# A change to a kernel

A Trainium2 kernel in raw Bass. Each change is traced through the code before it is run; then its result is given, and at the end why.

## The kernel

This version passes the check below. Parts that the changes do not touch are left out, as marked.

~~~python
from contextlib import ExitStack
import numpy as np
import concourse.bass as bass
from concourse import mybir
F32 = mybir.dt.float32
F16 = mybir.dt.float16
I32 = mybir.dt.int32
ALU = mybir.AluOpType
ACT = mybir.ActivationFunctionType
AX = mybir.AxisListType
P = 128
N_NODES = 3125
D = 256
# ... lines 14 to 16 left out
NT = -(-N_NODES // P)
NP = NT * P
LAST = N_NODES - (NT - 1) * P
REL_ROW = -(-LAST // 32) * 32
EROWS = 80
ECOLS = N_EDGES // EROWS
BLOCK = 125
KB = ECOLS // BLOCK
# ... lines 25 to 43 left out
BANK = 512
# ... lines 45 to 52 left out
def max_tiles(experts):
    return 2 * NP // P + experts
# ... lines 55 to 62 left out
        def sem(name):
            self.held.append(self.nc.alloc_semaphore(tag + name))
            return self.held[-1]
# ... lines 66 to 68 left out
def tile_loop(engine, step, n=2, ahead=0, behind=0):
    first = max(1, -(-behind // n))
    whole = (NT - ahead) // n
    for t in range(first * n):
        step(t // n, t % n)
    with engine.Fori(first, whole) as k:
        for b in range(n):
            step(k, b)
    for t in range(whole * n, NT):
        step(t // n, t % n)
def past(t):
    return isinstance(t, int) and t >= NT
def early(t):
    return isinstance(t, int) and t < 0
def rows(t):
    return bass.ds(t * P, P)
def used_rows(t, whole=False):
    return slice(0, REL_ROW) if isinstance(t, int) and t == NT - 1 and not whole else slice(0, P)
def tile_of(a, t):
    return a[:, bass.ds(t, 1), :].rearrange("p a d -> p (a d)")
# ... lines 89 to 94 left out
def build_counts(nc, ins, cst, dr):
    with ExitStack() as ctx:
        sb = lambda n, s, d=F32: ctx.enter_context(nc.sbuf_tensor(n, s, d))
        sem = cst.semaphores.stage("graph_")
        pb = lambda n: ctx.enter_context(nc.psum_tensor(n, [P, BANK], F32))
# ... lines 100 to 115 left out
        first = sb("first", [EROWS, KB])
        block_no, block_i = sb("block_no", [P, WG]), sb("block_i", [P, WG], I32)
        inside, begin, begin_i = sb("inside", [P, WG]), sb("begin", [P, WG]), sb("begin_i", [P, WG], I32)
        key_row, key_place, key_rel, key_node = (sb(f"key_{n}", [P, NWIN], F16) for n in ("row", "place", "rel", "node"))
# ... lines 120 to 125 left out
        zeros = sb("zeros", [P, D])
# ... lines 127 to 137 left out
        consts, slow_consts, zeroed, filled = sem("consts"), sem("slow_consts"), sem("zeroed"), sem("filled")
        beyond_ready, counted, block_ready, begin_ready = (sem("beyond_ready"), sem("counted"), sem("block_ready"),
                                                           sem("begin_ready"))
# ... lines 141 to 162 left out
        with nc.Block() as block:
            @block.sync
            def _(sp):
# ... lines 166 to 171 left out
                sp.wait_ge(zeroed, 1)
                load_layer(sp, ins, cst, 0)
                for g in range(WG):
# ... lines 175 to 183 stand in the diff
                    out, pattern, base=base, channel_multiplier=step, allow_small_or_imprecise_dtypes=True)
                nc.gpsimd.memset(tail[:], TAG + (NOWHERE << 16)).then_inc(padded, 1)
                iota(base[:], [[WIN, NWIN]])
                iota(limit[:], [[WIN * P, WG]], step=WIN)
# ... lines 188 to 192 left out
                iota(row_no[:], [[1, P], [0, SUB]])
                iota(place_no[:], [[1, PLACES], [0, SUB]]).then_inc(consts, 1)
# ... lines 195 to 197 left out
                for g in range(WG):
                    pool.indirect_dma_start(rows_at[:, g, :], None, blocks, bass.IndirectOffsetOnAxis(
                        ap=block_i[:, g:g + 1], axis=0)).then_inc(rows_loaded[g], 16)
                for g in range(WG):
                    if g < 2:
                        pool.wait_ge(begin_ready, g + 1)
                    pool.indirect_dma_start(edges[:, g, :], None, dr.packed, bass.IndirectOffsetOnAxis(
                        ap=begin_i[:, g:g + 1], axis=0)).then_inc(edges_loaded[g], 16)
# ... lines 206 to 220 left out
                iota(cell_no[:], [[1, SLOW_S * SLOW_N]]).then_inc(slow_consts, 1)
                pool.wait_ge(bank_done, ALL_MOVED)
                nc.gpsimd.memset(cst.counts[:, :, STEPS * WSTEP * WIN:NP], 0.0).then_inc(padded, 1)
            @block.vector
            def _(dve):
                shr, shl, both, either = (ALU.logical_shift_right, ALU.logical_shift_left, ALU.bitwise_and, ALU.bitwise_or)
                nc.vector.memset(zeros[:], 0.0).then_inc(zeroed, 1)
# ... lines 228 to 327 left out
                edge, node, tile_no, rel, row, u, low_u, key, node_key, tile_off = (x.bitcast(F32) for x in words_of[0:10])
# ... lines 329 to 334 left out
                def slow_step(block, t, c, k):
# ... lines 336 to 381 left out
                    nc.vector.tensor_scalar(is_cell_rel[:, 0:N_REL], cell_no[here, 0:N_REL], rel, None, ALU.is_equal).then_inc(slow_hot, 1)
# ... lines 383 to 390 left out
                dve.sem_inc(slow_finished, 1)
# ... lines 392 to 400 left out
            def _(pe):
# ... lines 402 to 446 left out
                nc.tensor.matmul(ps_small[:, MISSED_COL:MISSED_COL + 1], cst.ones[:], missed[:, 0:1], start=True, stop=True,
                                 skip_group_check=True).then_inc(summed, 1)
# ... lines 449 to 457 left out
                def slow_step(block, t, c, k):
                    pe.wait_ge(slow_hot, k + 1)
                    nc.tensor.matmul(ps[0][:, 0:SLOW_S * SLOW_N], is_cell_row, is_cell, start=True, stop=True, skip_group_check=True)
                    nc.tensor.matmul(ps[1][REST_ROWS, 0:SLOW_N], is_cell_rel, is_cell_node, start=True, stop=True,
                                     skip_group_check=True).then_inc(slow_done, 1)
# ... lines 463 to 502 left out
def project(nc, ins, cst, dr, layer, source, parts):
    norm = layer == 0
    with ExitStack() as ctx:
        tag = f"proj{layer}_"
        sb = lambda n, s, d=F32: ctx.enter_context(nc.sbuf_tensor(tag + n, s, d))
        sem = cst.semaphores.stage(tag)
        weights, bias, w_loaded = cst.layer_weights, cst.layer_bias, cst.layer_loaded
        w_count = 16 * LAYER_LOADS * (layer + 1)
        B = 4
        h = [sb(f"h{b}", [P, D]) for b in range(B)]
        hn = [sb(f"hn{b}", [P, D]) for b in range(2)] if norm else h
        hT = [sb(f"hT{b}", [P, KD, P]) for b in range(2)]
        rest = [sb(f"rest{b}", [P, D]) for b in range(2)]
# ... lines 516 to 525 left out
        loop = lambda engine, step, ahead=3: tile_loop(engine, step, n=B, ahead=ahead, behind=2)
        with nc.Block() as block:
            @block.sync
            def _(sp):
                def load(t, b):
                    sp.dma_start(h[b][:], source[rows(t), :]).then_inc(h_loaded[b], 16)
# ... lines 532 to 634 left out
def aggregate(nc, ins, cst, dr, tag, parts, target, relu=False, residual=None, relations=False, mixture=None,
              next_layer=None):
    with ExitStack() as ctx:
        sb = lambda n, s, d=F32: ctx.enter_context(nc.sbuf_tensor(tag + n, s, d))
        pair = lambda n, s, d=F32: [sb(f"{n}{b}", s, d) for b in range(2)]
        bank = lambda n, s: [ctx.enter_context(nc.psum_tensor(tag + f"{n}{b}", s, F32)) for b in range(2)]
        sem = cst.semaphores.stage(tag)
        own, total, out = pair("own", [P, D]), pair("total", [P, D]), pair("out", [P, D])
        ps = bank("ps", [P, 2 * D])
        loaded = [sem(f"loaded{b}") for b in range(2)]
        stored = [sem(f"stored{b}") for b in range(2)]
        summed, taken, ready = sem("summed"), sem("taken"), sem("ready")
        if mixture is not None:
            E, router, router_bias, gamma, beta, logit = mixture
# ... lines 649 to 656 left out
            normed, turned, xT_ready, scored, logit_ready = (sem("normed"), sem("turned"), sem("xT_ready"),
                                                             sem("scored"), sem("logit_ready"))
        per_tile = 1 + (residual is not None)
        loop = lambda engine, step: tile_loop(engine, step, ahead=2, behind=3 if mixture is not None else 0)
        with nc.Block() as block:
            @block.sync
            def _(sp):
                def load(t, b):
                    sp.dma_start(own[b][:], dr.own[rows(t), :]).then_inc(loaded[b], 16)
                    if residual is not None:
                        sp.dma_start(before[b][:], residual[rows(t), :]).then_inc(loaded[b], 16)
# ... lines 668 to 695 left out
            def _(pe):
# ... lines 697 to 701 left out
                def score(u, b):
                    pe.wait_ge(w_loaded, 64)
                    pe.wait_ge(xT_ready, u + 1)
# ... lines 705 to 709 left out
                def step(k, b):
                    t = k * 2 + b
                    if not at_start(k):
                        pe.wait_ge(taken, t - 1)
# ... lines 714 to 729 left out
            def _(act):
                def copy_turned(u, b):
                    act.wait_ge(turned, u + 1)
                    nc.scalar.copy(xT[b][:], ps_t[b][:]).then_inc(xT_ready, 1)
# ... lines 734 to 746 left out
            def _(dve):
                def token(u, b, stores):
# ... lines 749 to 758 left out
                def keep_logit(u, b):
                    dve.wait_ge(scored, u + 1)
                    nc.vector.tensor_tensor(tile_of(logit, u), ps_l[b][:, 0:E], bias[:], ALU.add).then_inc(logit_ready, 1)
                def step(k, b):
# ... lines 763 to 768 left out
                    if relations:
                        nc.vector.scalar_tensor_tensor(out[b][:], ps[b][:, D:2 * D], 1.0 / LO_SCALE, total[b][:],
                                                       ALU.mult, ALU.add).then_inc(taken, 1)
                        return
                    nc.vector.scalar_tensor_tensor(total[b][:], ps[b][:, D:2 * D], 1.0 / LO_SCALE, total[b][:],
                                                   ALU.mult, ALU.add).then_inc(taken, 1)
                    dve.drain()
                    dve.wait_ge(loaded[b], (k + 1) * (16 * per_tile))
# ... lines 777 to 784 left out
                    last.then_inc(ready, 1)
# ... lines 786 to 797 left out
                if mixture is not None:
                    dve.sem_inc(logit_ready, 2)
# ... lines 800 to 804 left out
def score_rows(nc, cst, dr, tag, x, stats, E, router, router_bias, tokens, logit, beta):
    with ExitStack() as ctx:
        sb = lambda n, s, d=F32: ctx.enter_context(nc.sbuf_tensor(tag + n, s, d))
        bank = lambda n, s: [ctx.enter_context(nc.psum_tensor(tag + f"{n}{b}", s, F32)) for b in range(2)]
        sem = cst.semaphores.stage(tag)
        weights, bias = sb("router", [P, KD, E]), sb("bias", [P, E])
        dev, inv = sb("dev", [P, NT]), sb("inv", [P, NT])
        B = 4
# ... lines 813 to 818 left out
        turned, xT_ready, scored, logit_ready = sem("turned"), sem("xT_ready"), sem("scored"), sem("logit_ready")
        loop = lambda engine, step: tile_loop(engine, step, n=B, behind=B)
        with nc.Block() as block:
            @block.sync
            def _(sp):
# ... lines 824 to 826 left out
                def step(k, b):
                    t = k * B + b
                    sp.wait_ge(kept, t + 1)
                    sp.dma_start(dr.tokens[rows(t), :], tile_of(tokens, t)).then_inc(stored, 16)
# ... lines 831 to 833 left out
            def _(pe):
                pe.wait_ge(w_loaded, 32)
                def score(u, b):
                    pe.wait_ge(xT_ready, u + 1)
# ... lines 838 to 853 left out
            def _(act):
                nc.scalar.preload_act_table(ACT.Sqrt)
                nc.scalar.activation(dev[:], stats[:, :, 1], ACT.Sqrt, bias=cst.eps[:]).then_inc(std_ready, 1)
                def step(k, b):
                    t = k * B + b
                    act.wait_ge(turned, t + 1)
                    nc.scalar.copy(xT[b % 2][:], ps_t[b % 2][:]).then_inc(xT_ready, 1)
                    nc.scalar.copy(tile_of(tokens, t), xn[b][:]).then_inc(kept, 1)
                loop(act, step)
            @block.vector
            def _(dve):
                dve.sem_inc(logit_ready, 2)
# ... lines 866 to 869 left out
                def keep_logit(u, b):
                    dve.wait_ge(scored, u + 1)
                    nc.vector.tensor_tensor(tile_of(logit, u), ps_l[b][:, 0:E], bias[:], ALU.add).then_inc(logit_ready, 1)
                def step(k, b):
# ... lines 874 to 877 left out
                    nc.vector.tensor_scalar(xn[b][:], tile_of(x, t), stats[:, bass.ds(t, 1), 0], inv[:, bass.ds(t, 1)],
                                            ALU.subtract, ALU.mult).then_inc(normed, 1)
# ... lines 880 to 892 left out
def route(nc, cst, dr, tag, E, logit, plan, expert_weights):
    with ExitStack() as ctx:
        sb = lambda n, s, d=F32: ctx.enter_context(nc.sbuf_tensor(tag + n, s, d))
        sem = cst.semaphores.stage(tag)
        pb = lambda n, s: ctx.enter_context(nc.psum_tensor(tag + n, s, F32))
        MT = plan.token.shape[1]
        BITS = P.bit_length() - 1
        HALF = NP // 2
# ... lines 901 to 905 left out
        chosen = [sb(f"chosen{c}", [P, NT, E]) for c in range(2)]
        either = sb("either", [P, NT, E])
        ratio = sb("ratio", [P, NT])
        sums = sb("sums", [P, E, NT])
        upto = sb("upto", [P, E, NT])
        tiles = sb("tiles", [P, E])
        tiles_i = sb("tiles_i", [P, E], I32)
        ends = sb("ends", [P, E])
        ones = sb("ones_e", [P, E])
        base = sb("base", [P, E])
        slot = either
        slot_f = [sb(f"slot_f{c}", [P, NT]) for c in range(2)]
        slot_part = [[sb(f"slot_part{c}_{i}", [P, NT], I32) for i in range(2)] for c in range(2)]
        slot_at = [[sb(f"slot_at{c}_{i}", [P, NT], F16) for i in range(2)] for c in range(2)]
# ... lines 920 to 927 stand in the diff
        token_ready = sem("token_ready")
        with nc.Block() as block:
            @block.sync
# ... lines 931 to 941 left out
            def _(pe):
                pe.wait_ge(picked, 1)
                flat = either[:].rearrange("p t e -> p (t e)")
                nc.tensor.matmul(ps_rank[:, 0:NT * E], cst.before[:], flat, start=True, stop=True)
                nc.tensor.matmul(ps_sum[:, 0:NT * E], cst.ones[:], flat, start=True, stop=True).then_inc(ranked, 1)
# ... lines 947 to 954 stand in the diff
                dve.wait_ge(consts, 1)
                wide = lambda a: a.unsqueeze(2).to_broadcast([P, NT, E])
                for c in range(2):
                    nc.vector.tensor_reduce(top[c][:], logit[:], AX.X, ALU.max)
                    dve.drain()
                    nc.vector.tensor_tensor(key[:], logit[:], wide(top[c][:]), ALU.is_equal)
                    dve.drain()
                    nc.vector.scalar_tensor_tensor(key[:], key[:], -100.0, expert_no[:], ALU.mult, ALU.add)
# ... lines 963 to 965 left out
                    nc.vector.tensor_tensor(chosen[c][:], key[:], wide(least[:]), ALU.is_equal)
# ... lines 967 to 970 left out
                nc.vector.tensor_tensor(either[:], chosen[0][:], chosen[1][:], ALU.add).then_inc(picked, 1)
# ... lines 972 to 999 left out
                to_all = lambda a, n: a.unsqueeze(1).to_broadcast([P, n, NT])
                dve.wait_ge(numbered, 1)
                for c in range(2):
                    nc.vector.tensor_tensor(key[:], slot[:], chosen[c][:], ALU.mult)
# ... lines 1004 to 1006 left out
                    nc.vector.tensor_copy(plan.slot[c][:], slot_f[c][:])
                    dve.drain()
                    nc.vector.tensor_scalar(slot_part[c][0][:], plan.slot[c][:], P - 1, None, ALU.bitwise_and)
                    nc.vector.tensor_scalar(slot_part[c][1][:], plan.slot[c][:], BITS, None, ALU.logical_shift_right)
                    dve.drain()
                    for i in range(2):
                        nc.vector.tensor_copy(slot_at[c][i][:], slot_part[c][i][:])
# ... lines 1014 to 1023 stand in the diff
                nc.vector.tensor_scalar(least[:], ratio[:], 1.0, None, ALU.add)
                dve.drain()
                nc.vector.reciprocal(plan.weight[0][:], least[:])
# ... lines 1027 to 1033 stand in the diff
                                                                         allow_small_or_imprecise_dtypes=True)
                iota(expert_no[:], [[0, NT], [1, E]], 0)
                nc.gpsimd.memset(ones[:], 1.0)
                nc.gpsimd.memset(first_of[:], 1.0)
# ... lines 1038 to 1043 stand in the diff
                    pool.indirect_dma_start(expert_weights.fetched[b][:], None, dr.tokens, bass.IndirectOffsetOnAxis(
                        ap=plan.token[:, b:b + 1], axis=0)).then_inc(expert_weights.fetch_done[b], 16)
def open_experts(ctx, nc, cst, tag, experts, w1, w2, b1, buffers):
    weights = Weights()
    sb = lambda n, s: ctx.enter_context(nc.sbuf_tensor(tag + n, s, F32))
    sem = cst.semaphores.stage(tag)
    weights.up = [sb(f"up{b}", [P, KD, HID]) for b in range(buffers)]
    weights.down = [sb(f"down{b}", [P, KH, D]) for b in range(buffers)]
    weights.b1, weights.b1_rows, weights.b1_loaded = b1, sb("b1_rows", [experts * KH, P]), sem("b1_loaded")
    weights.fetched, weights.fetch_done = [sb(f"fetched{b}", [P, D]) for b in range(2)], [sem(f"fetch_done{b}") for b in range(2)]
    weights.loaded = [sem(f"w_loaded{b}") for b in range(buffers)]
    weights.w1, weights.w2, weights.buffers, weights.experts = w1, w2, buffers, experts
    return weights
def load_expert(sp, weights, e, b):
    sp.dma_start(weights.up[b][:], weights.w1[bass.ds(e, 1)].rearrange("a (k p) h -> p (a k) h", p=P)).then_inc(
        weights.loaded[b], 16)
    sp.dma_start(weights.down[b][:], weights.w2[bass.ds(e, 1)].rearrange("a (k p) d -> p (a k) d", p=P)).then_inc(
        weights.loaded[b], 16)
def run_experts(nc, cst, dr, tag, weights, b2, function, plan):
    with ExitStack() as ctx:
        sb = lambda n, s, d=F32: ctx.enter_context(nc.sbuf_tensor(tag + n, s, d))
        sem = cst.semaphores.stage(tag)
        pb = lambda n, s: ctx.enter_context(nc.psum_tensor(tag + n, s, F32))
        E, B = weights.experts, weights.buffers
        up, down, w_loaded = weights.up, weights.down, weights.loaded
        b1_rows, b1_loaded = weights.b1_rows, weights.b1_loaded
        b1_col = sb("b1_col", [P, E * KH])
        b2_all = sb("b2_all", [P, E, D])
# ... lines 1072 to 1087 stand in the diff
                plan.bounds[0:1, bass.ds(e, 1), :].rearrange("p e c -> p (e c)"), engines=[engine.engine],
                min_val=0, max_val=most)
            return start, nc.s_assert_within(end, 1, most, skip_runtime_bounds_check_because="an expert has a tile")
        def expert_loop(engine, step):
            with engine.Fori(0, E // B) as k:
                for b in range(B):
                    step(k * B + b, k, b, *bounds(engine, k * B + b))
# ... lines 1095 to 1132 stand in the diff
                nc.tensor.transpose(ps_b[:, 0:E * KH], b1_rows[:], cst.ident[0:E * KH, 0:E * KH]).then_inc(b1_turned, 1)
                def turn(q):
                    pe.wait_ge(x_ready, q + 1)
                    for c in range(KD):
                        last = nc.tensor.transpose(ps_x[:, c, :], x[:, c * P:(c + 1) * P], cst.ident[:])
                    last.then_inc(x_turned, 1)
                turn(0)
                def step(e, k, b, start, end):
                    with pe.Fori(start, end) as q:
                        pe.wait_ge(w_loaded[b], k * 32 + 32)
                        pe.wait_ge(xT_ready, q + 1)
# ... lines 1144 to 1149 left out
                        pe.wait_ge(y_ready, q + 1)
                        for c in range(KH):
                            if c % 2 == 0:
                                pe.wait_ge(hT_ready, q * KH + (c + 2))
                            last = nc.tensor.matmul(ps_y[:, 0:D], hT[:, c, :], down[b][:, c, :],
# ... lines 1155 to 1160 stand in the diff
                act.wait_ge(b1_turned, 1)
                nc.scalar.copy(b1_col[:], ps_b[:, 0:E * KH])
                act.drain()
                def step(e, k, b, start, end):
                    with act.Fori(start, end) as q:
                        for c in range(KH):
                            act.wait_ge(h_ready, q * KH + (c + 1))
                            nc.scalar.activation(hT[:, c, :], ps_h[c][:, 0:P], function,
                                                 bias=b1_col[:, bass.ds(e * KH + c, 1)]).then_inc(hT_ready, 1)
                expert_loop(act, step)
            @block.vector
            def _(dve):
                dve.sem_inc(y_ready, 1)
                dve.wait_ge(x_turned, 2)
                nc.vector.tensor_copy(xT[:], ps_x[:]).then_inc(xT_ready, 1)
                dve.wait_ge(b2_loaded, 16)
                def step(e, k, b, start, end):
                    with dve.Fori(start, end) as q:
                        dve.wait_ge(x_turned, q + 3)
# ... lines 1180 to 1188 stand in the diff
    with ExitStack() as ctx:
        sb = lambda n, s, d=F32: ctx.enter_context(nc.sbuf_tensor(tag + n, s, d))
        pair = lambda n, s, d=F32: [sb(f"{n}{b}", s, d) for b in range(2)]
        sem = cst.semaphores.stage(tag)
        B = 4
        y = [[sb(f"y{b}_{c}", [P, D]) for c in range(2)] for b in range(B)]
        mixed, out, small = pair("mixed", [P, D]), pair("out", [P, D]), pair("small", [P, 10])
        got = [sem(f"got{b}") for b in range(B)]
        stored = [sem(f"stored{b}") for b in range(2)]
        var_ready, std_ready, taken = sem("var_ready"), sem("std_ready"), sem("taken")
        begun, inverted = sem("begun"), sem("inverted")
        if final:
# ... lines 1201 to 1208 stand in the diff
            vectors = sb("vectors", [P, D])
            v_loaded, cleared = sem("v_loaded"), sem("cleared")
            v_hi_ready, v_rest_ready = sem("v_hi_ready"), sem("v_rest_ready")
        loop = lambda engine, step: tile_loop(engine, step, n=B, ahead=2, behind=2)
        buffer = lambda k, b: (k * 2 + b // 2, b % 2)
        with nc.Block() as block:
            @block.sync
            def _(sp):
# ... lines 1217 to 1244 stand in the diff
                    sp.wait_ge(stored[b], 16 * uses(b))
                    if not final:
                        sp.wait_ge(hn_stored[b], 16 * uses(b))
            @block.gpsimd
# ... lines 1249 to 1265 stand in the diff
                def split(u, b):
                    act.wait_ge(normed, u + 1)
                    live = used_rows(u)
                    nc.scalar.copy(tile_of(parts, u)[live, 0:D], hn[b % 2][live, :]).then_inc(hi_ready, 1)
                def low(u, b):
                    act.wait_ge(rest_ready, u + 1)
                    live = used_rows(u)
                    nc.scalar.activation(tile_of(parts, u)[live, D:2 * D], rest[b % 2][live, :], ACT.Copy,
# ... lines 1274 to 1295 left out
            def _(dve):
                if final:
                    dve.wait_ge(w_loaded, 16)
                def norm_of(u, use, b):
                    mean, inv = small[b][:, 6:7], small[b][:, 9:10]
                    if final:
                        nc.vector.scalar_tensor_tensor(normal[b][:], mixed[b][:], mean, scale[:], ALU.subtract,
                                                       ALU.mult).then_inc(centred, 1)
                    else:
                        if not early(u - 2):
                            dve.wait_ge(hn_stored[b], use * 16)
                        nc.vector.tensor_scalar(hn[b][:], out[b][:], mean, inv, ALU.subtract, ALU.mult).then_inc(normed, 1)
# ... lines 1308 to 1310 left out
                def last_of(u, use, b):
                    if not early(u - 2):
                        dve.wait_ge(stored[b], use * 16)
                    nc.vector.scalar_tensor_tensor(out[b][:], normal[b][:], small[b][:, 9:10], tile_of(base, u), ALU.mult,
                                                   ALU.add).then_inc(ready, 1)
                def remain(u, b):
# ... lines 1317 to 1319 left out
                    nc.vector.tensor_tensor(rest[b][:], hn[b][:], tile_of(parts, u)[:, 0:D], ALU.subtract).then_inc(rest_ready, 1)
                def step(k, b):
                    t = k * B + b
# ... lines 1323 to 1334 stand in the diff
                        inverse_of(t - 1, before_d)
                        if final:
                            norm_of(t - 1, before_use, before_d)
                    whole = mixed if final else out
                    if not final and not early(t - 2):
                        dve.wait_ge(stored[d], use * 16)
                    dve.wait_ge(begun, t + 1)
                    nc.vector.scalar_tensor_tensor(whole[d][:], y[b][1][:], plan.weight[1][:, bass.ds(t, 1)], mixed[d][:],
                                                   ALU.mult, ALU.add).then_inc(taken, 1)
                    if behind:
# ... lines 1345 to 1350 left out
                    dve.wait_ge(taken, t + 1)
# ... lines 1352 to 1357 left out
                u, use, d = NT - 1, (NT - 1) // 2, (NT - 1) % 2
# ... lines 1359 to 1373 left out
def gru(nc, ins, cst, dr, sums, states, source, result, stats):
    G = 3 * D
    GC = G // P
    with ExitStack() as ctx:
        sb = lambda n, s, d=F32: ctx.enter_context(nc.sbuf_tensor("gru_" + n, s, d))
        sem = cst.semaphores.stage("gru_")
        pb = lambda n, s: ctx.enter_context(nc.psum_tensor("gru_" + n, s, F32))
        B = 4
# ... lines 1382 to 1386 left out
        before = [sb(f"before{b}", [P, D]) for b in range(B)]
# ... lines 1388 to 1394 left out
        taken = [sb(f"taken{b}", [P, D]) for b in range(2)]
# ... lines 1396 to 1406 left out
        loaded = [sem(f"loaded{b}") for b in range(B)]
        turned, xT_ready, product = sem("turned"), sem("xT_ready"), sem("product")
        pre_ready, gate_ready, cand_ready, new_ready, used = (sem("pre_ready"), sem("gate_ready"), sem("cand_ready"),
                                                             sem("new_ready"), sem("used"))
        loop = lambda engine, step: tile_loop(engine, step, n=B, ahead=1)
        with nc.Block() as block:
            @block.sync
            def _(sp):
# ... lines 1415 to 1418 left out
                def step(k, b):
# ... lines 1420 to 1422 left out
                    sp.dma_start(x[b][0][:], sums[rows(t), :]).then_inc(loaded[b], 16)
                    sp.dma_start(x[b][1][:], states[rows(t), :]).then_inc(loaded[b], 16)
                    sp.dma_start(before[b][:], source[rows(t), :]).then_inc(loaded[b], 16)
                loop(sp, step)
            @block.tensor
            def _(pe):
# ... lines 1429 to 1439 left out
                def turn(b, loads):
                    pe.wait_ge(loaded[b], loads * 48)
# ... lines 1442 to 1445 left out
                def step(k, b):
# ... lines 1447 to 1449 left out
                    pe.wait_ge(xT_ready, t + 1)
# ... lines 1451 to 1464 left out
            def _(act):
# ... lines 1466 to 1469 left out
                def copy_turned(t, d):
                    act.wait_ge(turned, t + 1)
                    nc.scalar.copy(xT[d][:], ps_t[d][:]).then_inc(xT_ready, 1)
# ... lines 1473 to 1485 left out
            def _(dve):
# ... lines 1487 to 1504 left out
                def step(k, b):
# ... lines 1506 to 1511 left out
                    dve.sem_inc(pre_ready, 1)
# ... lines 1513 to 1516 left out
                    dve.wait_ge(loaded[b], (k + 1) * 48)
# ... lines 1518 to 1520 left out
                    nc.vector.tensor_scalar(taken[d][:], gate[d][:, D:2 * D], -1.0, 1.0, ALU.mult, ALU.add)
                    nc.vector.tensor_tensor(kept[d][:], kept[d][:], before[b][:], ALU.add).then_inc(used, 1)
                loop(dve, step)
                dve.drain()
                finish(NT - 1, (NT - 1) % 2)
def four_blocks(nc, ins, out):
    scratch = lambda n, r, c=D: nc.dram_tensor(n, [r, c], F32, kind="Internal").ap()
    dr = Scratch()
    dr.x0, dr.x1, dr.x2 = (scratch(f"x{i}", NP) for i in range(3))
# ... lines 1530 to 1536 stand in the diff
        cst.semaphores = Semaphores(nc)
        cst.ident, cst.ones, cst.before = sb("ident", [P, P]), sb("ones", [P, P]), sb("before", [P, P])
        cst.lo_scale, cst.eps = sb("lo_scale", [P, D]), sb("eps", [P, 1])
        with ExitStack() as graph:
            gb = lambda n, s, d=F32: graph.enter_context(nc.sbuf_tensor(n, s, d))
            cst.counts = gb("counts", [P, NT, NP], F16)
            cst.inv_deg = gb("inv_deg", [P, NT])
            E0 = ins["L0_ffn_Wr"].shape[1]
            logit0 = gb("logit0", [P, NT, E0])
            with ExitStack() as gnn:
                layers = lambda n, s: gnn.enter_context(nc.sbuf_tensor(n, s, F32))
                cst.layer_weights, cst.layer_bias = layers("layer_weights", [P, KD, 2 * D]), layers("layer_bias", [P, D])
                cst.layer_loaded = cst.semaphores.stage("layer_")("loaded")
                build_counts(nc, ins, cst, dr)
                with nc.sbuf_tensor("parts", [P, NT, 2 * D], F16) as parts:
# ... lines 1552 to 1558 left out
                                           logit0) if last else None)
            def plan_for(stack, tag, experts):
                pb = lambda n, s, d=F32: stack.enter_context(nc.sbuf_tensor(tag + n, s, d))
                plan = Plan()
# ... lines 1563 to 1569 stand in the diff
                cst.semaphores.clear()
                with ExitStack() as matrices:
                    weights = open_experts(matrices, nc, cst, "experts0_", E0, ins["L0_ffn_W1"], ins["L0_ffn_W2"],
                                           ins["L0_ffn_b1"], 2)
                    route(nc, cst, dr, "route0_", E0, logit0, plan, weights)
                    run_experts(nc, cst, dr, "experts0_", weights, ins["L0_ffn_b2"], ACT.Gelu, plan)
                with nc.sbuf_tensor("parts_rel", [P, NT, 2 * D], F16) as parts:
                    combine(nc, cst, dr, "combine0_", plan, source=dr.x1, target=dr.x2, parts=parts, normed_out=dr.hn,
                            relvectors=ins["L1_gnn_relvectors"])
                    aggregate(nc, ins, cst, dr, "agg_rel_", parts, dr.red, relations=True)
        E1 = ins["L1_ffn_gate_w"].shape[1]
        x3, stats3 = sb("x3", [P, NT, D]), sb("x3_stats", [P, NT, 2])
        gru(nc, ins, cst, dr, dr.red, dr.hn, dr.x2, x3, stats3)
        with ExitStack() as mix:
            plan = plan_for(mix, "mix1_", E1)
            tokens = mix.enter_context(nc.sbuf_tensor("tokens1", [P, NT, D], F32))
# ... lines 1586 to 1608 left out
~~~

## The check

Each version is built for the chip and then run in the instruction-level simulator with its race detector on. The run must end, and the outputs must be finite and agree with the reference within bounds. A version can fail by a data race, a semaphore race, a deadlock, NaN or inf, wrong values, a read of memory that it has not written, or a refusal by the build. The simulator fills memory that was never written with NaN and refuses most reads of bytes that still belong to an earlier tile.

## Change 1, to the kernel above

~~~diff
--- before.py
+++ after.py
@@ -175,9 +175,7 @@
                     sp.wait_ge(edges_loaded[g], 16)
                 sp.dma_start(dr.x0[0:N_NODES, :], ins["x"]).then_inc(filled, 16)
                 sp.dma_start(dr.x0[N_NODES:NP, :], zeros[0:NP - N_NODES, :]).then_inc(filled, 16)
-                with sp.Fori(0, dr.slots.shape[0] // P) as q:
-                    sp.dma_start(dr.slots[rows(q), :], zeros[:]).then_inc(filled, 16)
-                sp.wait_ge(filled, 16 * (2 + dr.slots.shape[0] // P))
+                sp.wait_ge(filled, 16 * 2)
             @block.gpsimd
             def _(pool):
                 iota = lambda out, pattern, base=0, step=0: nc.gpsimd.iota(
@@ -920,8 +918,10 @@
         number = sb("number", [P, P, NT], F16)
         token_no = sb("token_no", [P, NT], F16)
         at_place = sb("at_place", [P, P, NT], F16)
-        token_at = sb("token_at", [P, MT, NT], F16)
-        ps_rank, ps_sum, ps_token = pb("ps_rank", [P, BANK]), pb("ps_sum", [P, BANK]), pb("ps_token", [P, BANK])
+        token_at = sb("token_at", [P, 2, MT, NT], F16)
+        taken, kind, spare_row = sb("taken", [P, MT]), sb("kind", [P, MT]), sb("spare_row", [P, 1])
+        ps_rank, ps_sum = pb("ps_rank", [P, BANK]), pb("ps_sum", [P, BANK])
+        ps_token = [pb(f"ps_token{c}", [P, BANK]) for c in range(2)]
         consts, numbered = sem("consts"), sem("numbered")
         gap_ready, exp_ready, picked, ranked, placed, tokens_known = (
             sem("gap_ready"), sem("exp_ready"), sem("picked"), sem("ranked"), sem("placed"), sem("tokens_known"))
@@ -947,8 +947,9 @@
                 for c in range(2):
                     pe.wait_ge(placed, c + 1)
                     for t in range(NT):
-                        last = nc.tensor.matmul(ps_token[:, 0:MT], at_place[:, :, t], token_at[:, :, t],
-                                                start=c == 0 and t == 0, stop=c == 1 and t == NT - 1, skip_group_check=True)
+                        last = nc.tensor.matmul(ps_token[c][:, 0:2 * MT], at_place[:, :, t],
+                                                token_at[:, :, :, t].rearrange("p i m -> p (i m)"),
+                                                start=t == 0, stop=t == NT - 1, skip_group_check=True)
                     last.then_inc(tokens_known, 1)
             @block.vector
             def _(dve):
@@ -1014,10 +1015,10 @@
                     dve.drain()
                     if c > 0:
                         dve.wait_ge(tokens_known, c)
-                    nc.vector.tensor_tensor(token_at[:], number[:, 0:MT, :], to_all(slot_at[c][1][:], MT), ALU.is_equal)
+                    nc.vector.tensor_tensor(token_at[:, 1], number[:, 0:MT, :], to_all(slot_at[c][1][:], MT), ALU.is_equal)
                     nc.vector.tensor_tensor(at_place[:], number[:], to_all(slot_at[c][0][:], P), ALU.is_equal)
                     dve.drain()
-                    nc.vector.tensor_tensor(token_at[:], token_at[:], to_all(token_no[:], MT), ALU.mult)
+                    nc.vector.tensor_tensor(token_at[:, 0], token_at[:, 1], to_all(token_no[:], MT), ALU.mult)
                     dve.drain()
                     dve.sem_inc(placed, 1)
                 dve.wait_ge(exp_ready, 1)
@@ -1027,7 +1028,19 @@
                 dve.drain()
                 nc.vector.tensor_tensor(plan.weight[1][:], plan.weight[0][:], ratio[:], ALU.mult)
                 dve.wait_ge(tokens_known, 2)
-                nc.vector.tensor_scalar(plan.token[:], ps_token[:, 0:MT], float(HALF), None, ALU.add).then_inc(token_ready, 1)
+                nc.vector.tensor_copy(taken[:], ps_token[0][:, 0:MT])
+                dve.drain()
+                nc.vector.tensor_tensor(taken[:], ps_token[1][:, 0:MT], taken[:], ALU.add)
+                dve.drain()
+                nc.vector.tensor_scalar(plan.token[:], taken[:], float(HALF), None, ALU.add).then_inc(token_ready, 1)
+                nc.vector.tensor_copy(kind[:], ps_token[0][:, MT:2 * MT])
+                dve.drain()
+                nc.vector.scalar_tensor_tensor(kind[:], ps_token[1][:, MT:2 * MT], 2.0, kind[:], ALU.mult, ALU.add)
+                dve.drain()
+                nc.vector.scalar_tensor_tensor(taken[:], kind[:], float(NP), taken[:], ALU.mult, ALU.add)
+                nc.vector.tensor_scalar(kind[:], kind[:], 0.0, spare_row[:, 0:1], ALU.is_equal, ALU.mult)
+                dve.drain()
+                nc.vector.scalar_tensor_tensor(plan.row[:], taken[:], float(HALF - NP), kind[:], ALU.add, ALU.add)
             @block.gpsimd
             def _(pool):
                 iota = lambda out, pattern, step, base=0: nc.gpsimd.iota(out, pattern, base=base, channel_multiplier=step,
@@ -1038,6 +1051,7 @@
                 pool.drain()
                 nc.gpsimd.memset(first_of[:, :, 0:1], 0.0).then_inc(consts, 1)
                 iota(token_no[:], [[P, NT]], 1, -HALF)
+                iota(spare_row[:], [[0, 1]], 1, 3 * NP - HALF)
                 iota(number[:], [[1, P], [0, NT]], 0).then_inc(numbered, 1)
                 pool.wait_ge(token_ready, 1)
                 for b in range(2):
@@ -1072,16 +1086,17 @@
         fetched, fetch_done = weights.fetched, weights.fetch_done
         x, x_ready = sb("x", [P, D]), sem("x_ready")
         index_ready, fetch_begun = sem("index_ready"), sem("fetch_begun")
-        index = [sb(f"index{b}", [P, 1], I32) for b in range(2)]
+        index, row = ([sb(f"{n}{b}", [P, 1], I32) for b in range(2)] for n in ("index", "row"))
         xT = sb("xT", [P, KD, P])
         hT = sb("hT", [P, KH, P])
-        y = sb("y", [P, D])
+        y = sb("y", [P, 2, D])
         ps_x, ps_y, ps_b = pb("ps_x", [P, KD, P]), pb("ps_y", [P, BANK]), pb("ps_b", [P, BANK])
         ps_h = [pb(f"ps_h{c}", [P, BANK]) for c in range(KH)]
         b1_turned, b2_loaded = sem("b1_turned"), sem("b2_loaded")
         x_turned, xT_ready = sem("x_turned"), sem("xT_ready")
         h_ready, hT_ready, y_product, y_ready = sem("h_ready"), sem("hT_ready"), sem("y_product"), sem("y_ready")
-        y_stored, y_free = sem("y_stored"), sem("y_free")
+        y_stored, y_free = [sem(f"y_stored{b}") for b in range(2)], sem("y_free")
+        row_ready, store_begun = sem("row_ready"), sem("store_begun")
         most = max_tiles(E)
         def bounds(engine, e):
             _, (start, end) = nc.values_load_multi_w_load_instructions(
@@ -1095,38 +1110,52 @@
         with nc.Block() as block:
             @block.sync
             def _(sp):
-                def store_tiles(e):
-                    start, end = bounds(sp, e)
-                    with sp.Fori(start, end) as q:
-                        sp.wait_ge(y_ready, q + 2)
-                        sp.dma_start(dr.slots[rows(q), :], y[:]).then_inc(y_stored, 16)
-                        sp.wait_ge(y_stored, (q + 1) * 16)
-                        sp.sem_inc(y_free, 1)
-                sp.sem_inc(y_free, 1)
+                def pass_tiles(e):
+                    _, end = bounds(sp, e)
+                    sp.wait_ge(y_ready, end + 1)
                 sp.dma_start(b2_all[:], b2.partition_broadcast(P)).then_inc(b2_loaded, 16)
                 with sp.Fori(0, E // B - 1) as k:
                     for b in range(B):
-                        store_tiles(k * B + b)
+                        pass_tiles(k * B + b)
                         load_expert(sp, weights, k * B + (b + B), b)
-                for b in range(B):
-                    store_tiles(E - B + b)
             @block.gpsimd
             def _(pool):
                 total = pool.value_load(plan.bounds[0:1, E - 1, 1:2], min_val=1, max_val=most)
                 pool.sem_inc(x_turned, 1)
-                with pool.Fori(0, total // 2 + 1) as k:
+                pool.sem_inc(y_free, 2)
+                def fetch(k, b):
+                    pool.wait_ge(fetch_done[b], k * 16 + 16)
+                    pool.wait_ge(x_turned, k * 2 + (b + 1))
+                    nc.gpsimd.tensor_copy(index[b][:], plan.token[:, bass.ds(k * 2 + (b + 2), 1)]).then_inc(index_ready, 1)
+                    nc.gpsimd.tensor_copy(x[:], fetched[b][:]).then_inc(x_ready, 1)
+                    pool.wait_ge(index_ready, k * 2 + (b + 1))
+                    pool.wait_ge(x_ready, k * 2 + (b + 1))
+                    pool.sem_inc(fetch_begun, 1)
+                    pool.indirect_dma_start(fetched[b][:], None, dr.tokens, bass.IndirectOffsetOnAxis(
+                        ap=index[b][:], axis=0)).then_inc(fetch_done[b], 16)
+                def store(k, b):
+                    pool.wait_ge(y_ready, k * 2 + (b + 2))
+                    nc.gpsimd.tensor_copy(row[b][:], plan.row[:, bass.ds(k * 2 + b, 1)]).then_inc(row_ready, 1)
+                    pool.wait_ge(row_ready, k * 2 + (b + 1))
+                    pool.sem_inc(store_begun, 1)
+                    pool.indirect_dma_start(dr.chosen, bass.IndirectOffsetOnAxis(ap=row[b][:], axis=0), y[:, b, :],
+                                            None).then_inc(y_stored[b], 16)
+                for b in range(2):
+                    fetch(0, b)
+                for b in range(2):
+                    fetch(1, b)
+                    store(0, b)
+                pairs = nc.s_assert_within((total + 1) // 2 + 1, 3, most // 2 + 2,
+                                           skip_runtime_bounds_check_because="an expert has a tile")
+                with pool.Fori(2, pairs) as k:
                     for b in range(2):
-                        pool.wait_ge(fetch_done[b], k * 16 + 16)
-                        pool.wait_ge(x_turned, k * 2 + (b + 1))
-                        nc.gpsimd.tensor_copy(index[b][:], plan.token[:, bass.ds(k * 2 + (b + 2), 1)]).then_inc(index_ready, 1)
-                        nc.gpsimd.tensor_copy(x[:], fetched[b][:]).then_inc(x_ready, 1)
-                        pool.wait_ge(index_ready, k * 2 + (b + 1))
-                        pool.wait_ge(x_ready, k * 2 + (b + 1))
-                        pool.sem_inc(fetch_begun, 1)
-                        pool.indirect_dma_start(fetched[b][:], None, dr.tokens, bass.IndirectOffsetOnAxis(
-                            ap=index[b][:], axis=0)).then_inc(fetch_done[b], 16)
+                        fetch(k, b)
+                        pool.wait_ge(y_stored[b], k * 16 - 16)
+                        pool.sem_inc(y_free, 1)
+                        store(k - 1, b)
                 for b in range(2):
-                    pool.wait_ge(fetch_done[b], (total // 2) * 16 + 32)
+                    pool.wait_ge(y_stored[b], pairs * 16 - 16)
+                    pool.wait_ge(fetch_done[b], pairs * 16 + 16)
             @block.tensor
             def _(pe):
                 pe.wait_ge(b1_loaded, 16)
@@ -1155,6 +1184,10 @@
                                                     start=c == 0, stop=c == KH - 1)
                         last.then_inc(y_product, 1)
                 expert_loop(pe, step)
+                total = pe.value_load(plan.bounds[0:1, E - 1, 1:2], min_val=1, max_val=most)
+                pe.wait_ge(xT_ready, total + 1)
+                pe.wait_ge(x_ready, total + 2)
+                pe.sem_inc(x_turned, 1)
             @block.scalar
             def _(act):
                 nc.scalar.preload_act_table(function)
@@ -1180,9 +1213,13 @@
                         nc.vector.tensor_copy(xT[:], ps_x[:]).then_inc(xT_ready, 1)
                         dve.wait_ge(y_product, q + 1)
                         dve.wait_ge(y_free, q + 1)
-                        nc.vector.tensor_tensor(y[:], ps_y[:, 0:D], b2_all[:, bass.ds(e, 1), :].rearrange(
-                            "p a d -> p (a d)"), ALU.add).then_inc(y_ready, 1)
+                        nc.vector.tensor_tensor(y[:, bass.ds(q % 2, 1), :].rearrange("p a d -> p (a d)"), ps_y[:, 0:D],
+                                                b2_all[:, bass.ds(e, 1), :].rearrange("p a d -> p (a d)"),
+                                                ALU.add).then_inc(y_ready, 1)
                 expert_loop(dve, step)
+                total = dve.value_load(plan.bounds[0:1, E - 1, 1:2], min_val=1, max_val=most)
+                dve.wait_ge(row_ready, total + 0)
+                dve.sem_inc(y_ready, 1)
 def combine(nc, cst, dr, tag, plan, source=None, target=None, parts=None, normed_out=None, relvectors=None, tokens=None,
             base=None, gamma=None, output=None):
     final = output is not None
@@ -1201,8 +1238,8 @@
             normal, scale, w_loaded = pair("normal", [P, D]), sb("gamma", [P, D]), sem("w_loaded")
             centred, ready = sem("centred"), sem("ready")
         else:
-            x, hn, rest = pair("x", [P, D]), pair("hn", [P, D]), pair("rest", [P, D])
-            loaded = [sem(f"loaded{b}") for b in range(2)]
+            x = [sb(f"x{b}", [P, D]) for b in range(B)]
+            hn, rest = pair("hn", [P, D]), pair("rest", [P, D])
             hn_stored = [sem(f"hn_stored{b}") for b in range(2)]
             normed, hi_ready, rest_ready, lo_ready = sem("normed"), sem("hi_ready"), sem("rest_ready"), sem("lo_ready")
             rels = slice(REL_ROW, REL_ROW + N_REL)
@@ -1217,28 +1254,33 @@
                 if final:
                     sp.dma_start(scale[:], gamma.partition_broadcast(P)).then_inc(w_loaded, 16)
                 def load(t, b):
-                    sp.dma_start(x[b % 2][:], source[rows(t), :]).then_inc(loaded[b % 2], 16)
+                    if not final:
+                        sp.dma_start(x[b][:], source[rows(t), :]).then_inc(got[b], 16)
+                    for c in range(2):
+                        sp.dma_start(y[b][c][:], dr.chosen[bass.ds(c * NP + t * P, P), :]).then_inc(got[b], 16)
                 def store_normed(u, b):
                     sp.wait_ge(normed, u + 1)
                     sp.dma_start(normed_out[rows(u), :], hn[b % 2][:]).then_inc(hn_stored[b % 2], 16)
                 def step(k, b):
                     t = k * B + b
-                    sp.wait_ge(ready if final else taken, t + 1)
+                    sp.wait_ge(taken, t + 1)
+                    if not past(t + B):
+                        load(t + B, b)
+                    if final:
+                        sp.wait_ge(ready, t + 1)
                     if not final:
                         sp.dma_start(target[rows(t), :], out[b % 2][:]).then_inc(stored[b % 2], 16)
-                        if not past(t + 2):
-                            load(t + 2, b)
                         if not early(t - 1):
                             store_normed(t - 1, b + 1)
                     elif past(t + 1):
                         sp.dma_start(output[t * P:N_NODES, :], out[b % 2][0:LAST, :]).then_inc(stored[b % 2], 16)
                     else:
                         sp.dma_start(output[rows(t), :], out[b % 2][:]).then_inc(stored[b % 2], 16)
+                for b in range(B):
+                    load(b, b)
                 if not final:
-                    load(0, 0)
-                    load(1, 1)
                     sp.dma_start(vectors[rels, :], relvectors).then_inc(v_loaded, 16)
-                loop(sp, step)
+                tile_loop(sp, step, n=B, ahead=B, behind=2)
                 if not final:
                     store_normed(NT - 1, NT - 1)
                 for b in range(2):
@@ -1249,17 +1291,6 @@
             def _(pool):
                 if not final:
                     nc.gpsimd.memset(parts[REL_ROW:P, NT - 1, :], 0.0).then_inc(cleared, 1)
-                def gather(t):
-                    if t >= B:
-                        pool.wait_ge(taken, t - B + 1)
-                    for c in range(2):
-                        pool.indirect_dma_start(y[t % B][c][:], None, dr.slots, bass.IndirectOffsetOnAxis(
-                            ap=plan.slot[c][:, t:t + 1], axis=0)).then_inc(got[t % B], 16)
-                gather(0)
-                gather(1)
-                for t in range(NT):
-                    if t + 2 < NT:
-                        gather(t + 2)
             @block.scalar
             def _(act):
                 nc.scalar.preload_act_table(ACT.Sqrt)
@@ -1323,12 +1354,9 @@
                     use, d = buffer(k, b)
                     behind = not early(t - 1)
                     before_use, before_d = buffer(k, b - 1) if b > 0 else buffer(k - 1, B - 1)
-                    dve.wait_ge(got[b], k * 32 + 32)
-                    if final:
-                        start = tile_of(tokens, t)
-                    else:
-                        dve.wait_ge(loaded[d], use * 16 + 16)
-                        start = x[d][:]
+                    loads = 32 if final else 48
+                    dve.wait_ge(got[b], k * loads + loads)
+                    start = tile_of(tokens, t) if final else x[b][:]
                     nc.vector.scalar_tensor_tensor(mixed[d][:], y[b][0][:], plan.weight[0][:, bass.ds(t, 1)], start,
                                                    ALU.mult, ALU.add).then_inc(begun, 1)
                     if behind:
@@ -1530,7 +1558,7 @@
     dr.h1, dr.h2 = scratch("h1", NP), scratch("h2", NP)
     dr.own, dr.hn, dr.red = scratch("own", NP), scratch("hn", NP), scratch("red", NP)
     dr.packed = nc.dram_tensor("packed", [N_EDGES + 2 * P, 1], I32, kind="Internal").ap()
-    dr.tokens, dr.slots = scratch("tokens", NP), scratch("slots", max_tiles(16) * P)
+    dr.tokens, dr.chosen = scratch("tokens", NP), scratch("chosen", 2 * NP + P)
     with ExitStack() as ctx:
         sb = lambda n, s, d=F32: ctx.enter_context(nc.sbuf_tensor(n, s, d))
         cst = Resident()
@@ -1563,7 +1591,7 @@
                 plan.weight = [pb(f"weight{c}", [P, NT]) for c in range(2)]
                 plan.slot = [pb(f"slot{c}", [P, NT], I32) for c in range(2)]
                 plan.bounds = pb("bounds", [1, experts, 2], I32)
-                plan.token = pb("token", [P, max_tiles(experts) + 4], I32)
+                plan.token, plan.row = (pb(n, [P, max_tiles(experts) + 6], I32) for n in ("token", "row"))
                 return plan
             with ExitStack() as mix:
                 plan = plan_for(mix, "mix0_", E0)
~~~

### Trace

1. Hunks in order, with NT = 25, NP = 3200, HALF = 1600.
- `build_counts`: zero fill of `dr.slots` removed, `filled` wait 32.
- `route` buffers: `token_at` doubled; new `taken`, `kind`, `spare_row`; two `ps_token` banks.
- `route` PE: one group per choice, 2·MT columns.
- `route` DVE: plane 1 is the mask, plane 0 the token.
- `route` DVE tail: computes `plan.token` and `plan.row`.
- `route` Pool: `spare_row` iota.
- `run_experts` buffers: `row`, `y` doubled, `y_stored[2]`, `row_ready`, `store_begun`.
- SP only passes tiles; Pool fetches and scatters to `dr.chosen`.
- PE tail: extra `x_turned`.
- DVE writes `y[q % 2]`; extra `y_ready`.
- `combine`: four `x`, `loaded` removed.
- `combine` SP: plain loads from `dr.chosen` on `got[b]`.
- Pool gather removed.
- DVE waits `got[b]` in units of 32 or 48.
- `dr.chosen` has 2·NP + P = 6528 rows.
- `plan.token` and `plan.row` are most + 6 wide.

2. Matmul in `route`. With 16 experts MT = 72, so 144 columns fit one bank and MT ≤ 128 fits `number`. The strides MT·NT and NT merge in `(i m)`. Four banks are in use, each group opens with `start=t == 0`, and `dve.wait_ge(tokens_known, c)` guards both planes before the rewrite.

3. Row arithmetic. Choice 0: kind 1, (tok − 1600) + 3200 − 1600 = tok. Choice 1: kind 2, row 3200 + tok. Empty slot: 0 − 1600 + 8000 + p = 6400 + p, inside 6528 rows. Each DVE instruction has at most one PSUM input. `spare_row` is written just before the iota that raises `numbered`, on the same partitions per core, and DVE waits on `numbered`.

4. DVE neighbours in the tail. Every read-after-write has a `dve.drain()`. One pair has none: `scalar_tensor_tensor(taken, kind, NP, taken)` reads `kind`, and the next instruction overwrites `kind`. The Trainium skill, "VectorE: DVE Perf Modes", warns only of read-after-write on one engine; on write-after-read the Trainium skill does not say. This stays a minor suspicion.

5. Fetch chain. Fetch j = 2k + b waits `x_turned ≥ j + 1`. The count is 1 from Pool plus one per turn; the DVE wait `q + 3` puts turn(q + 1) inside step q (those PE lines are left out). The count ends at total + 2.
- total = 58: pairs = 30, last j = 59, needs 60, met by turn(58).
- total = 59: pairs = 31, last j = 61, needs 62. The PE tail supplies it after `x_ready ≥ 61`, which fetch 60 raises.
- The highest token column is total + 4, below most + 6. `fetch_done` ends at 16·(pairs + 1), matching the final wait.

6. Can `y_free` deadlock? It starts at 2. Tile 2 needs 3, raised at k = 2, b = 0 after fetch 4 (needs turn(3)) and `y_stored[0] ≥ 16`. DVE itself waits for turn(3) before its `y_free` wait, and turn(3) needs only fetch 3 from the prologue. Tile 30 needs fetch 32, so turn(31), in the same pattern. The last tile needs fetch total + 1, which exists for both parities. The wait `k * 16 - 16` is store q − 2 on the same half, so the overwrite of `y` is ordered.

7. Extra `y_ready`. Stores run j = 0 … 2·pairs − 3. For total = 59 store 59 waits for 61. DVE gives it after `row_ready ≥ 59`, raised in store 58 after Pool has seen `y_ready ≥ 60`, so the extra increment follows the last real one. `pass_tiles` waits `end + 1`, the `y` of tile end − 1, which follows that expert's last matmul; the weight reload is safe.

8. Are two scatters to `dr.chosen` ordered? Store j is issued after `y_stored[b]` for store j − 2 only. No line waits for store j − 1, which signals the other semaphore. Occupied slots name distinct rows, but every empty slot on partition p in every tile names row 6400 + p.
- total = 59, k = 30: `store(29, 0)` sends tile 58, the last expert's tail tile, with its empty partitions going to spare rows. Then come `fetch(30, 1)`, the wait on `y_stored[1]`, and `store(29, 1)`, which sends column 59, wholly empty, to rows 6400 … 6527.
- Between them stand waits on `fetch_done`, `x_turned`, `index_ready`, `x_ready`, `y_ready` and `row_ready`. The `y_ready` increment depends on `row_ready`, not on the landing of store 58.
- The Trainium skill, "DMA: Bandwidth & Descriptors", states that two DMAs on the same queue or engine are not ordered and that only the completion semaphore orders them.

So two unordered writes meet on the same DRAM rows whenever total is odd and tile total − 1 is not full. The same happens when an expert with a single partial tile follows another partial tile. `run_experts` serves two mixtures, so an odd total in at least one is likely. The rows are never read, so values are unharmed.

9. Reads of `dr.chosen` in `combine`. Rows 0 … 6399 are loaded with no zero fill behind them, pad tokens 3125 … 3199 included. The printed routing lines span all [P, NT, E] and `max_tiles` counts 2·NP slots, so every token gets two rows. The lines that compute slots are left out.

10. `combine` loop. `ahead=B` gives whole = 5: the dynamic trips reach t = 19 (load 23), t = 20 loads 24, and t = 21 is `past`. `load(t + B, b)` follows `taken ≥ t + 1`, whose instruction follows `begun`, covering `x[b]` and both `y[b]`; this replaces the removed Pool wait on `taken`. DVE waits for the full 48·(k + 1), or 32·(k + 1) when final, and no later load shares `got[b]` in flight.

11. SBUF in the first `combine`, bytes per partition, taking E0 = 16: counts 160000, inv_deg 100, logit0 1600, constants 2564, plan 400 + 128 + 576, parts 25600, y 8192, mixed and out 4096, small 80, x 4096, hn and rest 4096, vectors 1024. The sum is 212552. The Trainium skill, "SBUF — State Buffer", gives about 208 KiB, 212992 bytes. Rounding small tensors to 64 bytes gives about 212864, too close to that figure to call. E0 is not printed, and a smaller value leaves more room.

12. Weighing. The counts close for both parities, the row values are right, and the space likely fits narrowly. A refusal for space would come first, but the sum does not show one. The fault the printed lines do show is step 8: unordered scatter writes to the spare rows of `dr.chosen`, dependent on the routing data but likely over two mixtures. The undrained `kind` pair of step 4 points to the same class. The forecast is a data race.

Verdict before the run: it fails with a data race (chance of passing: 36 in 100).

### Result

The version failed with a data race.

~~~text
RaceCondition: Single-core race (core 0)
WRITE(chosen) without proper synchronization with prior op WRITE(chosen) that updates experts0_y_stored0 to 432, but this WRITE only waited on experts0_y_stored0 >= 416 since its last clear or decrement (1 increments before that are not counted). Both are SDMA packets (numbered per (queue, engine) ring, over the whole run, in the order their producers registered them): prior is packet #119 on SWDGE queue 0 (qPoolDynamic) engine 12; current is packet #121 on SWDGE queue 0 (qPoolDynamic) engine 12: same ring (engine 12), but no packet from #119 up to (not including) #121 carries DMB or WB, and a [cut]
Prior Instruction I-5942 :  PL DMACopy out=[dt.float32@chosen_set:[[256, 6528], [1, 256]]] in=[dt.float32@experts0_y_set:[[512, 128], [1, 256]], dt.int32@experts0_row0_set:[[1, 128], [1, 1]], R[Pool_last_index_5940]] queue=qPoolDynamic mode=Copy oob_is_err=True cce_op=AluOpType.bypass single_packet=False ant_dge_precooked=False  update:S[experts0_y_stored0]+=16
Current Instruction I-5973 :  PL DMACopy out=[dt.float32@chosen_set:[[256, 6528], [1, 256]]] in=[dt.float32@experts0_y_set+256:[[512, 128], [1, 256]], dt.int32@experts0_row1_set:[[1, 128], [1, 1]], R[Pool_last_index_5971]] queue=qPoolDynamic mode=Copy oob_is_err=True cce_op=AluOpType.bypass single_packet=False ant_dge_precooked=False  update:S[experts0_y_stored1]+=16
~~~

## Trying a fix

Step 8 found this. 432 on `experts0_y_stored0` is the 27th even store, tile 52; the current WRITE on `experts0_y_stored1` is tile 53, so `pairs` is 28 and 416 is `k * 16 - 16` at k = 27. Needed: adjacent columns must name disjoint spare rows, keeping two scatters in flight.

~~~diff
--- before.py
+++ after.py
@@ -920,5 +920,5 @@
         at_place = sb("at_place", [P, P, NT], F16)
         token_at = sb("token_at", [P, 2, MT, NT], F16)
-        taken, kind, spare_row = sb("taken", [P, MT]), sb("kind", [P, MT]), sb("spare_row", [P, 1])
+        taken, kind, spare_row = sb("taken", [P, MT]), sb("kind", [P, MT]), sb("spare_row", [P, 2])
         ps_rank, ps_sum = pb("ps_rank", [P, BANK]), pb("ps_sum", [P, BANK])
         ps_token = [pb(f"ps_token{c}", [P, BANK]) for c in range(2)]
@@ -1039,5 +1039,8 @@
                 dve.drain()
                 nc.vector.scalar_tensor_tensor(taken[:], kind[:], float(NP), taken[:], ALU.mult, ALU.add)
-                nc.vector.tensor_scalar(kind[:], kind[:], 0.0, spare_row[:, 0:1], ALU.is_equal, ALU.mult)
+                kind_of = kind[:].rearrange("p (m c) -> p m c", c=2)
+                for c in range(2):
+                    nc.vector.tensor_scalar(kind_of[:, :, c], kind_of[:, :, c], 0.0, spare_row[:, c:c + 1], ALU.is_equal,
+                                            ALU.mult)
                 dve.drain()
                 nc.vector.scalar_tensor_tensor(plan.row[:], taken[:], float(HALF - NP), kind[:], ALU.add, ALU.add)
@@ -1052,5 +1055,5 @@
                 nc.gpsimd.memset(first_of[:, :, 0:1], 0.0).then_inc(consts, 1)
                 iota(token_no[:], [[P, NT]], 1, -HALF)
-                iota(spare_row[:], [[0, 1]], 1, 3 * NP - HALF)
+                iota(spare_row[:], [[P, 2]], 1, 3 * NP - HALF)
                 iota(number[:], [[1, P], [0, NT]], 0).then_inc(numbered, 1)
                 pool.wait_ge(token_ready, 1)
@@ -1559,5 +1562,5 @@
     dr.own, dr.hn, dr.red = scratch("own", NP), scratch("hn", NP), scratch("red", NP)
     dr.packed = nc.dram_tensor("packed", [N_EDGES + 2 * P, 1], I32, kind="Internal").ap()
-    dr.tokens, dr.chosen = scratch("tokens", NP), scratch("chosen", 2 * NP + P)
+    dr.tokens, dr.chosen = scratch("tokens", NP), scratch("chosen", 2 * NP + 2 * P)
     with ExitStack() as ctx:
         sb = lambda n, s, d=F32: ctx.enter_context(nc.sbuf_tensor(n, s, d))
~~~

Even columns now name spare rows 6400 to 6527 and odd ones 6528 to 6655, inside 6656 rows. Store j shares spare rows only with stores whose landing `y_stored[b]` has proved, so neighbours never meet. The SBUF cost is 4 bytes per partition. The paired view needs an even `MT`, that is an even number of experts, which `E // B` makes likely. A later fault in `combine`, never reached by this run, is the main risk. Chance of passing: 82 in 100.

The patched version failed with a data race.

~~~text
RaceCondition: Single-core race (core 0)
WRITE(route0_kind) without proper synchronization with prior op READ(route0_kind) which is DVE instruction #1199, but this WRITE is only synchronized with DVE instructions through #1198.
Prior Instruction I-5700 : DVE TensorScalarPtr out=[dt.float32@route0_taken_set:[[64, 128], [1, 64]]] in=[dt.float32@route0_kind_set:[[64, 128], [1, 64]], 3200, dt.float32@route0_taken_set:[[64, 128], [1, 64]]] op0=AluOpType.mult reverse0=False op1=AluOpType.add reverse1=False apply_transpose=False is_tensor_scalar_addr=False is_scalar_tensor_tensor=True is_tensor_tensor_scan=False negate_second_output=False 
[cut]
~~~

### A second try, on top of the first

The first try's patch fell short: its strided views exposed the pair that step 4 had left as a minor suspicion. This run stopped in `route`, before the scatters, so it does not test the spare rows. The prior READ, DVE instruction #1199, is the `scalar_tensor_tensor` that multiplies `kind` by 3200 into `taken`. The WRITE is synchronized only through #1198, and the text is cut before it names its instruction; it is likely the first strided `tensor_scalar`, the next to write `kind`. The unpatched version passed this point; its overwrite read and wrote the whole of `kind` in place, while the patched one takes every second column. The repair has to supply a wait for #1199 before `kind` is overwritten. A `dve.drain()` at the head of each pass of the loop gives it, and also parts the two interleaved halves.

~~~diff
--- before.py
+++ after.py
@@ -1041,4 +1041,5 @@
                 kind_of = kind[:].rearrange("p (m c) -> p m c", c=2)
                 for c in range(2):
+                    dve.drain()
                     nc.vector.tensor_scalar(kind_of[:, :, c], kind_of[:, :, c], 0.0, spare_row[:, c:c + 1], ALU.is_equal,
                                             ALU.mult)
~~~

The first drain completes the read of `kind` before either half is overwritten, the second separates the halves, and the drain already after the loop covers the final read into `plan.row`. No count or space changes. The width 64 in the message shows that `MT` is even and that the view was built. The spare rows by parity should then close the scatter race; what remains is `combine`, not yet reached by any run of this version. Chance of passing: 83 in 100.

The patched version passed the check.

The pass confirms both parts together: spare rows split by column parity, and a drain before each overwrite of half of `kind`. No run tested either drain alone, and the patched version was not run on a chip. The patch cures the fault and keeps two scatters in flight, giving up P more rows of `dr.chosen`. The drain between the disjoint halves is likely more order than needed. The first try's "`pairs` is 28" is too strong: k = 27 shows at least 28.

## Why change 1 failed

The rule comes from the Trainium skill, "DMA: Bandwidth & Descriptors": a shared queue or engine does not order two DMAs, and the completion semaphore does. The earlier kernel wrote distinct `rows(q)` and waited for each store.

The runs bear out that the clash was on the spare rows: splitting them by parity, with every wait of the scatters unchanged, removed it. Even columns use rows 6400 to 6527, odd ones 6528 to 6655, and from j = 2 on store j waits until store j − 2 has landed.

The first try brought a second race report. An instruction that overwrites a buffer must be ordered after an earlier instruction that reads it, and the check did not take the order of the DVE queue as enough for the strided overwrite.

`combine` reads rows 0 to 6399 only, so before the repair a chip would likely have kept correct outputs despite the clash (not run).

The trace in hindsight. Step 8 decided it: no wait on store j − 1, and a spare row shared by all tiles. Its total of 59 was an example, and one that cannot arise in the first mixture: with E0 = 8 `max_tiles` gives 58. The race was reported for stores 52 and 53 of that mixture.

The undrained `kind` pair of step 4 passed the check while the overwrite read and wrote the whole buffer in place, and failed once the overwrite was strided. The patched version has a drain there. Neither result settles anything for the chip. The space doubt of step 11 is settled, since the build succeeded.

Steps 5 and 6 inferred the place of `turn(q + 1)` in the PE step, whose lines are left out, from the DVE wait `q + 3`, and step 9 rested on left-out slot lines. Step 11 took E0 = 16 and guessed the rounding; the width 64 in the second message gives E0 = 8, since `MT` is 50 + E0 + 6.

To carry over. When indirect scatters alternate between buffers with one semaphore each, check whether filler indices of scatters that may be in flight together name the same destination row, and, if they do, whether the later scatter waits for the completion of the earlier. When a repair changes the access pattern of an in-place write, check again that every earlier read of the buffer is ordered before it.
